# A change to a kernel

A Trainium2 kernel in raw Bass. Each change is traced through the code before it is run; then its result is given, and at the end why.

## The inputs

The reference program's inputs, by name, type and shape:

~~~text
x: float32 [64, 64, 256]
ctx_2048: float32 [64, 64, 256]
mask_BxS2_ff1: float32 [64, 64]
g_xattn: float32 [2]
g_ffn: float32 [2]
L0_xattn_Wq: float32 [64, 64]
L0_xattn_bq: float32 [64]
L0_xattn_Wk: float32 [64, 64]
L0_xattn_bk: float32 [64]
L0_xattn_Wv: float32 [64, 64]
L0_xattn_bv: float32 [64]
L0_xattn_Wo: float32 [64, 64]
L0_xattn_bo: float32 [64]
L0_ffn_router_w: float32 [256, 8]
L0_ffn_gate_proj: float32 [8, 256, 128]
L0_ffn_up_proj: float32 [8, 256, 128]
L0_ffn_down_proj: float32 [8, 128, 256]
L1_xattn_Wq: float32 [256, 256]
L1_xattn_bq: float32 [256]
L1_xattn_Wk: float32 [256, 256]
L1_xattn_bk: float32 [256]
L1_xattn_Wv: float32 [256, 256]
L1_xattn_bv: float32 [256]
L1_xattn_Wqf: float32 [64, 16]
L1_xattn_Wkf: float32 [64, 16]
L1_xattn_Wo: float32 [256, 256]
L1_xattn_bo: float32 [256]
L1_ffn_ln_w: float32 [256]
L1_ffn_ff_ln_w: float32 [256]
L1_ffn_wq: float32 [256, 2048]
L1_ffn_wk: float32 [256, 512]
L1_ffn_wv: float32 [256, 512]
L1_ffn_wo: float32 [2048, 256]
L1_ffn_wg: float32 [256, 16]
L1_ffn_w1: float32 [16, 256, 256]
L1_ffn_w3: float32 [16, 256, 256]
L1_ffn_w2: float32 [16, 256, 256]
~~~

## The kernel

This version passes the check below. Parts that the changes do not touch are left out, as marked.

~~~python
from contextlib import ExitStack
import numpy as np
import concourse.bass as bass
from concourse import mybir
fp32 = mybir.dt.float32
fp32r = mybir.dt.float32r
ALU = mybir.AluOpType
ACT = mybir.ActivationFunctionType
AX = mybir.AxisListType.X
BATCH, SEQ, DIM = 64, 64, 256
ROWS = BATCH * SEQ
PART = 128
TILES = ROWS // PART
# ... lines 14 to 20 left out
        self.live = not isinstance(k, int) or 0 <= self.n < TILES
    def plus(self, d):
        return Tile(self.k, self.c + d)
def past(eng, sem, count):
    if not (isinstance(count, int) and count <= 0):
        eng.wait_ge(sem, count)
# ... lines 27 to 32 left out
def stage_softmax_attention(nc, x_in, x_out, ctx, c):
    HEADS, GROUPS, KC, T, HALF, PAIRS = 16, 4, 8, 256, 2, 8
# ... lines 35 to 37 left out
    sb = lambda n, s, d=fp32: st.enter_context(nc.sbuf_tensor("soft_" + n, s, d))
    sem = lambda n: nc.alloc_semaphore("soft_" + n)
    with st:
# ... lines 41 to 44 left out
        ident_f, ident = sb("ident_f", [PART, PART]), sb("ident", [PART, PART], fp32r)
# ... lines 46 to 56 left out
        top = sb("top", [PART, 2, HALF, PART], fp32r)
        peak = sb("peak", [PART, 2, T], fp32r)
        vaug = sb("vaug", [PART, 4, HALF, HEADS, 32])
        prob = sb("prob", [PART, 4, 2, 2 * T])
# ... lines 61 to 69 left out
        const_in, zeroed, gate_ready, shift_ready = sem("const_in"), sem("zeroed"), sem("gate"), sem("shift")
        ident_ready, rep_init, bias_mm = sem("ident"), sem("rep_init"), sem("bias_mm")
# ... lines 72 to 78 left out
        b_ready, prob_ready, pv_done, o_out = sem("b"), sem("prob"), sem("pv"), sem("o_out")
# ... lines 80 to 86 left out
        live = lambda n: 0 <= n < TILES
# ... lines 88 to 90 left out
        with nc.Block() as block:
            @block.sync
            def _(sp):
                for dst, src in ((w_in, c["sa_w_in"]), (w_out, c["sa_w_out"]), (cos_t, c["sa_cos"]),
                                 (sin_t, c["sa_sin"]), (cols, c["sa_cols"]), (ident_f, c["ident"])):
                    sp.dma_start(dst[:], src).then_inc(const_in, 16)
# ... lines 97 to 105 left out
                sp.wait_ge(zeroed, 6)
# ... lines 107 to 137 left out
            def _(pool):
                pool.memset(half_neg[:], -0.5).then_inc(zeroed, 1)
                pool.memset(roped[:], 0.0).then_inc(zeroed, 1)
                pool.memset(blank[:], 0.0).then_inc(zeroed, 1)
                pool.memset(top[:].bitcast(fp32), 0.0).then_inc(zeroed, 1)
                pool.memset(vaug[:], 0.0).then_inc(zeroed, 1)
                pool.wait_ge(zeroed, 5)
                pool.memset(vaug[:, :, :, :, KC:2 * KC], 1.0).then_inc(zeroed, 1)
                pool.wait_ge(zeroed, 6)
                pool.wait_ge(rep_init, 1)
                for i in every:
# ... lines 149 to 168 left out
                    if live(n):
# ... lines 170 to 173 left out
                        pool.tensor_tensor(roped[:], by_cos[:], by_sin[:], ALU.add).then_inc(roped_ready, 1)
                        pool.wait_ge(hi_ready, n + 1)
                        pool.tensor_tensor(parts[:, n % 2, 0:4:2, :], roped[:].rearrange("p (n t) -> p n t", n=2),
                                           parts[:, n % 2, 1:4:2, :].bitcast(fp32), ALU.subtract).then_inc(lo_ready, 1)
# ... lines 178 to 182 left out
            def _(act):
                act.wait_ge(const_in, 16 * NCONST)
                act.wait_ge(zeroed, 6)
# ... lines 186 to 189 left out
                def exp(i, k):
                    if live(i):
                        act.wait_ge(b_ready, PAIRS * i + k + 1)
                        past(act, pv_done, GROUPS * i + k // 2 - 1)
                        act.activation(prob[:, k % 4, :, :], p_b[:].rearrange("p (h s) -> p h s", h=2), ACT.Exp
                                       ).then_inc(prob_ready, 1)
# ... lines 196 to 240 left out
            def _(dve):
                dve.wait_ge(const_in, 16 * NCONST)
                dve.wait_ge(zeroed, 6)
                dve.tensor_copy(ident[:], ident_f[:]).then_inc(ident_ready, 1)
# ... lines 245 to 248 left out
                def rope(n, rotated):
# ... lines 250 to 254 left out
                    for s in range(2):
                        b = 2 * s + int(rotated)
                        dve.scalar_tensor_tensor(out=out[:, s * T:(s + 1) * T], in0=p_x[1][:, s * T:(s + 1) * T],
                                                 scalar=cols[:, b:b + 1], in1=table[:, s * T:(s + 1) * T],
                                                 op0=ALU.add, op1=ALU.mult).then_inc(done, 1)
# ... lines 260 to 271 left out
                for i in every:
# ... lines 273 to 288 left out
                    if live(new):
                        dve.wait_ge(rstd_ready, new + 1)
                        past(dve, qkrot_ready, new - 1)
                        dve.tensor_scalar(xn[:, new % 2, :], xt[:, new % RING, :], mv[:, 0:1], rstd[:],
                                          ALU.subtract, ALU.mult).then_inc(xn_ready, 1)
# ... lines 294 to 302 left out
            def _(pe):
                pe.wait_ge(const_in, 16 * NCONST)
# ... lines 305 to 336 left out
                def values(i, g):
                    if not live(i):
                        return
                    pe.wait_ge(prob_ready, PAIRS * i + 2 * g + 2)
# ... lines 341 to 441 left out
CHUNK = 512
# ... lines 443 to 449 left out
def stage_experts(nc, name, x_in, x_out, w_gate, w_up, w_down, c, EXPERTS, HIDDEN, TOP, norm, skip=None):
    KC = DIM // PART
# ... lines 452 to 467 left out
    sem = lambda n: nc.alloc_semaphore(f"{name}_{n}")
    xs_rows = c["moe_rows"]
    ys_rows = [nc.dram_tensor(f"{name}_ys_rows{h}", (SLOTS, DIM), fp32, kind="Internal").ap() for h in range(HALVES)]
    with st:
        def sb(n, s, d=fp32, of=st):
            return of.enter_context(nc.sbuf_tensor(f"{name}_{n}", s, d))
# ... lines 474 to 489 left out
        ident, router = sb("ident", [PART, PART]), sb("router", [PART, KC, EXPERTS])
# ... lines 491 to 508 left out
        p_s, p_rank, p_count, p_map = p_y, p_gu[0], p_gu[1], p_at[0]
        const_in, zeroed, gate_ready = sem("const_in"), sem("zeroed"), sem("gate")
# ... lines 511 to 514 left out
        t_ready, ht_ready, s_ready, score_out = sem("t"), sem("ht"), sem("s"), sem("score_out")
# ... lines 516 to 532 left out
        with nc.Block() as block:
            @block.sync
            def _(sp):
# ... lines 536 to 548 left out
                for dst, src in consts:
                    sp.dma_start(dst[:], src).then_inc(const_in, 16)
# ... lines 551 to 588 left out
            def _(pool):
                pool.memset(score[:], LOWEST).then_inc(zeroed, 1)
                pool.memset(taken[:], LOWEST).then_inc(zeroed, 1)
                for r in run:
                    pool.memset(r[:], 0.0).then_inc(zeroed, 1)
                pool.memset(half_neg[:], -0.5).then_inc(zeroed, 1)
                pool.wait_ge(zeroed, 5)
# ... lines 596 to 625 left out
            def _(act):
                act.wait_ge(const_in, 16 * NCONST)
                act.activation(gate[:], g_col[:], ACT.Tanh).then_inc(gate_ready, 1)
                act.wait_ge(zeroed, 5)
                def keep(j):
                    act.wait_ge(s_ready, j + 1)
# ... lines 632 to 635 left out
                def scores(h):
# ... lines 637 to 673 left out
            def _(dve):
                stats_done, routed, sums = Ticks(), Ticks(), Ticks()
                dve.wait_ge(zeroed, 5)
                dve.wait_ge(const_in, 16 * NCONST)
# ... lines 678 to 697 left out
                def scale(g):
                    dve.wait_ge(rstd_ready, g + 1)
                    for t in range(GRP * g, GRP * (g + 1)):
# ... lines 701 to 703 left out
                        else:
                            dve.tensor_scalar(hn[:, t, :], hn[:, t, :], mv[:, t, 0:1], rstd[:, t:t + 1],
                                              ALU.subtract, ALU.mult).then_inc(hn_ready, 1)
                def choose(h):
# ... lines 708 to 721 left out
                    dve.tensor_reduce(count[:], picked[:].rearrange("p t e -> p e t"), AX, ALU.add).then_inc(count_ready, 1)
                def share(h):
# ... lines 724 to 726 left out
                    dve.tensor_reduce(wsum[:], weight[:], AX, ALU.add).then_inc(route, routed.one())
# ... lines 728 to 737 left out
                def place(h):
# ... lines 739 to 743 left out
                    dve.tensor_reduce(blocks_of[:], above, AX, ALU.add).then_inc(route, routed.one())
# ... lines 745 to 747 left out
                    while d < EXPERTS:
                        dve.wait_ge(route, routed.n)
                        dve.tensor_tensor(run[1 - now][:, PAD:], run[now][:, PAD:],
                                          run[now][:, PAD - d:PAD + EXPERTS - d], ALU.add).then_inc(route, routed.one())
                        now, d = 1 - now, 2 * d
                    dve.wait_ge(route, routed.n)
                    dve.tensor_tensor(base[:], run[now][:, PAD:], blocks_of[:], ALU.subtract).then_inc(route, routed.one())
# ... lines 755 to 758 left out
                    dve.tensor_reduce(passed[:], ended[:], AX, ALU.add).then_inc(passed_ready, 1)
# ... lines 760 to 771 left out
                def match(h):
                    same = left[:, :, 0:EXPERTS]
                    for k in range(TOP):
# ... lines 775 to 779 left out
                        dve.tensor_reduce(wk[:, HT * h:HT * (h + 1), k], same, AX, ALU.add).then_inc(route, routed.one())
# ... lines 781 to 790 left out
                place(0)
# ... lines 792 to 795 left out
                for e in range(EXPERTS):
                    dve.wait_ge(whi_ready, e + 1)
                    dve.tensor_tensor(w_lo[:, e, :, :], raw[:, e % RAWS, :, :], w_hi[:, e, :, :].bitcast(fp32), ALU.subtract
                                      ).then_inc(wlo_ready, 1)
                choose(1)
                place(1)
                share(1)
                match(1)
                def combine(t):
                    dve.wait_ge(xd_in[t % 3], (32 if norm == "rms" else 16) * (t // 3 + 1))
                    dve.wait_ge(yg_in[t % 2], 16 * TOP * (t // 2 + 1))
                    row = xd[:, t % 3, :]
                    for k in range(TOP):
                        past(dve, added, sums.n if k else 0)
                        op = dve.scalar_tensor_tensor(out=row, in0=yg[:, t % 2, k, :], scalar=wk[:, t, k:k + 1], in1=row,
                                                      op0=ALU.mult, op1=ALU.add)
                        if norm == "layer" and k == TOP - 1:
# ... lines 813 to 815 left out
                    if norm == "rms":
                        dve.wait_ge(gate_ready, 1)
                        dve.wait_ge(added, sums.n)
                        dve.scalar_tensor_tensor(out=row, in0=row, scalar=gate[:], in1=sk[:, t % 3, :],
                                                 op0=ALU.mult, op1=ALU.add).then_inc(final, 1)
                for b in range(-2, ALL + 1):
                    if b + 2 < ALL:
                        dve.wait_ge(xhi_ready, b + 3)
                        past(dve, gu_mm, b + 1)
                        dve.tensor_tensor(xt_lo[:, b % 2, :, :], p_t[b % 2][:, 0:DIM].rearrange("p (k t) -> p k t", k=KC),
                                          xt_hi[:, b % 2, :, :].bitcast(fp32), ALU.subtract).then_inc(xlo_ready, 1)
# ... lines 827 to 837 left out
                    if t is not None:
# ... lines 839 to 842 left out
            def _(pe):
                pe.wait_ge(const_in, 16 * NCONST)
                def route_scores(j):
                    pe.wait_ge(ht_ready, j + 1)
                    past(pe, score_out, j - 1)
                    for t in range(2):
                        for k in range(KC):
                            mm = pe.matmul(p_s[j % 2][:, t * EXPERTS:(t + 1) * EXPERTS],
                                           ht[:, t * DIM + k * PART:t * DIM + (k + 1) * PART], router[:, k, :],
                                           start=(k == 0), stop=(k == KC - 1))
                    mm.then_inc(s_ready, 1)
                def scores(h):
                    for j in range(PAIRS * h, PAIRS * (h + 1)):
                        pe.wait_ge(hn_ready, 2 * j + 2)
                        past(pe, ht_ready, j - 1)
                        for t in range(2):
                            for k in range(KC):
                                mm = pe.transpose(p_t[j % 2][:, t * DIM + k * PART:t * DIM + (k + 1) * PART],
                                                  hn[:, 2 * j + t, k * PART:(k + 1) * PART], ident[:])
# ... lines 862 to 865 left out
                def ranks(h):
# ... lines 867 to 870 left out
                    for t in range(HT - 1):
                        rest = HT - 1 - t
                        mm = pe.matmul(ranks_[:, t + 1:, :], ones[:],
                                       picked[:, t:t + 1, :].to_broadcast([PART, rest, EXPERTS]),
# ... lines 875 to 877 left out
                    pe.matmul(p_map[0:1, 0:BLOCKS], passed[:], ident[:, 0:BLOCKS], start=True, stop=True
                              ).then_inc(map_ready, 1)
                scores(0)
                ranks(0)
                scores(1)
# ... lines 883 to 886 left out
                def turn_rows(b):
                    pe.wait_ge(xs_in[b % 3], 16 * (b // 3 + 1))
                    past(pe, xlo_ready, b - 1)
                    for k in range(KC):
                        mm = pe.transpose(p_t[b % 2][:, k * PART:(k + 1) * PART], xs[:, b % 3, k * PART:(k + 1) * PART],
                                          ident[:])
# ... lines 893 to 903 left out
                def turn_act(b):
                    pe.wait_ge(act_ready, b + 1)
                    past(pe, at_ready, b - 1)
                    for m in range(MC):
                        mm = pe.transpose(p_at[b % 2][:, m * PART:(m + 1) * PART],
                                          act_f[:, b % 2, m * PART:(m + 1) * PART], ident[:])
# ... lines 910 to 931 left out
def _layout_experts(a):
# ... lines 933 to 935 left out
    return {"ident": np.eye(128, dtype=f),
# ... lines 937 to 942 left out
def stage_linear_attention(nc, x_in, x_out, ctx, c):
    KC, TPC, HEADS, HC, F = 2, CHUNK // PART, 16, 16, 64
    PAIRS, HALF = HEADS // 2, 4
# ... lines 946 to 948 left out
    sb = lambda n, s, d=fp32: st.enter_context(nc.sbuf_tensor(f"la_{n}", s, d))
    sem = lambda n: nc.alloc_semaphore(f"la_{n}")
    with st:
# ... lines 952 to 954 left out
        ident, cols, mask = sb("ident", [PART, PART]), sb("cols", [PART, 8]), sb("mask", [PART, TILES])
# ... lines 956 to 961 left out
        t_hi, t_lo = (sb(n, [PART, 2, 2, KC, CHUNK], fp32r) for n in ("t_hi", "t_lo"))
        qk_hi, qk_lo = (sb(n, [PART, 2, 4, CHUNK], fp32r) for n in ("qk_hi", "qk_lo"))
        qf = sb("qf", [PART, 2, PAIRS, CHUNK])
# ... lines 965 to 970 left out
        bank = lambda n: st.enter_context(nc.psum_tensor(f"la_{n}", [PART, CHUNK], fp32))
        p_t, p_k, p_v, p_kv, p_q, p_y = (bank(n) for n in ("ptt", "pk", "pv", "pkv", "pq", "py"))
        p_p = [bank(f"pp{i}") for i in range(2)]
        const_in, zeroed, gate_ready = sem("const_in"), sem("zeroed"), sem("gate")
# ... lines 975 to 986 left out
        def live(ch):
            return not isinstance(ch.k, int) or 0 <= ch.n < CHUNKS
# ... lines 989 to 1007 left out
        with nc.Block() as block:
            @block.sync
            def _(sp):
                for dst, name in ((raw, "la_w"), (w_out, "la_w_out"), (ident, "ident"), (cols, "la_cols"),
                                  (mask, "la_mask"), (bv, "la_bv"), (bo, "la_bo")):
                    sp.dma_start(dst[:], c[name]).then_inc(const_in, 16)
# ... lines 1014 to 1034 left out
            def _(pool):
                pool.memset(half_neg[:], -0.5).then_inc(zeroed, 1)
                pool.memset(vb[:], 0.0).then_inc(zeroed, 1)
                pool.memset(kv[:], 0.0).then_inc(zeroed, 1)
                pool.wait_ge(zeroed, 3)
                for b in range(2):
                    pool.memset(vb[64 * b:64 * b + 64, :, :, b, :, HC:E], 1.0).then_inc(zeroed, 1)
# ... lines 1042 to 1048 left out
            def _(act):
                act.wait_ge(const_in, 16 * 7)
# ... lines 1051 to 1083 left out
            def _(dve):
                dve.wait_ge(const_in, 16 * 7)
                dve.wait_ge(whi_ready, 1)
                dve.tensor_tensor(w_lo[:], raw[:], w_hi[:].bitcast(fp32), ALU.subtract).then_inc(wlo_ready, 1)
                dve.wait_ge(gate_ready, 1)
                dve.wait_ge(zeroed, 5)
# ... lines 1090 to 1098 left out
                def normalise(ch):
                    dve.wait_ge(rstd_ready, ch.n + 1)
                    past(dve, t_ready, TPC * ch.n)
                    for t in range(TPC):
                        dve.tensor_scalar(hn[:, t, :], rows[:, ch.slot, 0, t, :], mv[:, t, 0:1], rstd[:, t:t + 1],
                                          ALU.subtract, ALU.mult).then_inc(hn_ready, 1)
                def chunk_step(ch):
                    new = ch.plus(1)
                    for t in range(TPC):
                        now, r1, r2, r4 = Row(ch, t), Row(ch, t - 1), Row(ch, t - 2), Row(ch, t - 4)
                        for half in range(2):
                            if now.live:
                                dve.wait_ge(kf_mm, 2 * now.n + half + 1)
                                past(dve, kv_mm, 2 * (now.n - 1))
                                dve.tensor_scalar(kf[:, now.slot, half * CHUNK:(half + 1) * CHUNK], p_k[:], 0.0,
                                                  mask[:, bass.ds(now.n, 1)], ALU.max, ALU.mult).then_inc(kf_ready, 1)
# ... lines 1115 to 1121 left out
                            if now.live and half == 0:
                                dve.wait_ge(v_mm, now.n + 1)
                                for b in range(2):
                                    p = slice(64 * b, 64 * b + 64)
                                    dve.tensor_tensor(vb[p, now.slot, :, b, :, 0:HC],
                                                      p_v[p, 0:DIM].rearrange("p (a h e) -> p a h e", a=PAIRS, h=2),
                                                      bv[p].rearrange("p (a h e) -> p a h e", a=PAIRS, h=2), ALU.add
# ... lines 1129 to 1131 left out
                            for m in due(t, half, *TRANSPOSE) if live(new) else ():
                                dve.wait_ge(thi_ready, TPC * new.n + m + 1)
                                at = slice(m * PART, (m + 1) * PART)
                                dve.tensor_tensor(t_lo[:, new.slot, :, :, at],
                                                  p_t[:].rearrange("p (x k t) -> p x k t", x=2, k=KC),
                                                  t_hi[:, new.slot, :, :, at].bitcast(fp32), ALU.subtract
                                                  ).then_inc(tlo_ready, 1)
                            for m in due(t, half, *QK) if live(new) else ():
                                dve.wait_ge(qkhi_ready, 4 * new.n + m + 1)
                                dve.scalar_tensor_tensor(out=qk_lo[:, new.slot, m, :], in0=p_p[m % 2][:],
                                                         scalar=cols[:, m:m + 1],
                                                         in1=qk_hi[:, new.slot, m, :].bitcast(fp32),
                                                         op0=ALU.add, op1=ALU.subtract).then_inc(qklo_ready, 1)
                            if r4.live and half == 1:
# ... lines 1146 to 1148 left out
                                dve.tensor_tensor(y[:], p_y[:, DIM:2 * DIM], bo[:], ALU.add).then_inc(y_ready, 1)
                                dve.wait_ge(y_ready, r4.n + 1)
                                dve.wait_ge(xr_s[r4.slot], 16 * (r4.turn + 1))
                                dve.scalar_tensor_tensor(out=xo[:, r4.slot, :], in0=y[:], scalar=gate[:],
                                                         in1=xr[:, r4.slot, :], op0=ALU.mult, op1=ALU.add).then_inc(xo_ready, 1)
                            if r2.live:
# ... lines 1155 to 1165 left out
                                for p, src in batches:
                                    dve.tensor_tensor(on[p, r2.slot, half * PART:(half + 1) * PART].rearrange("p (a h e) -> p a h e", a=HALF, h=2),
                                                      src[:, :, :, 0:HC],
                                                      rden[p, :, :].unsqueeze(3).to_broadcast([64, HALF, 2, HC]),
# ... lines 1170 to 1172 left out
            def _(pe):
                pe.wait_ge(const_in, 16 * 7)
                pe.wait_ge(wlo_ready, 1)
                pe.wait_ge(zeroed, 5)
# ... lines 1177 to 1188 left out
                def chunk_step(ch):
                    new = ch.plus(1)
                    for t in range(TPC):
                        now, r1, r2, r3, r4 = (Row(ch, t - d) for d in range(5))
                        for half in range(2):
                            if now.live:
# ... lines 1195 to 1198 left out
                                products(p_k[:], [(qk_hi[:, ch.slot, 2 + half, tok], qk_lo[:, ch.slot, 2 + half, tok],
                                                   w_hi[:, WFK:WFK + CHUNK], w_lo[:, WFK:WFK + CHUNK])]
# ... lines 1201 to 1221 left out
                            for m in due(t, half, *TRANSPOSE) if live(new) else ():
# ... lines 1223 to 1226 left out
                                for k in range(KC):
                                    at = slice(k * PART, (k + 1) * PART)
                                    pe.transpose(p_t[:, k * PART:(k + 1) * PART], hn[:, m, at], ident[:])
                                    mm = pe.transpose(p_t[:, DIM + k * PART:DIM + (k + 1) * PART],
                                                      rows[:, new.slot, 1, m, at], ident[:])
# ... lines 1232 to 1267 left out
                        if r3.live:
# ... lines 1269 to 1271 left out
                            for k in range(KC):
                                mm = pe.transpose(p_y[:, k * PART:(k + 1) * PART],
                                                  on[:, r3.slot, k * PART:(k + 1) * PART], ident[:])
                            mm.then_inc(ot_mm, 1)
                program(pe, chunk_step)
def _layout_linear_attention(a):
# ... lines 1278 to 1291 left out
    mask = np.ascontiguousarray(np.asarray(a["mask_BxS2_ff1"]).reshape(TILES, PART).T)
    return {"la_w": np.ascontiguousarray(np.concatenate([block(wq.T), block(wk.T), block(wv.T)] + feats, 1)),
            "la_w_out": np.ascontiguousarray(wo.T.reshape(2, PART, DIM).transpose(1, 0, 2)),
            "la_cols": cols, "la_mask": mask, "la_bv": np.tile(bv, (PART, 1)), "la_bo": np.tile(bo, (PART, 1)),
            "ident": np.eye(PART, dtype=f)}
QHEADS, KVHEADS, HD, RQ = 32, 8, 64, 4
def stage_causal_attention(nc, x_in, z_out, c):
    KC, PAIRS, TPC, M5 = 2, 4, CHUNK // PART, RQ + 1
    PIECE = 1024
    WQ, WK, WV, WO, WEND = 0, 4096, 5120, 6144, 10240
    PIECES = WEND // PIECE
    UNITS = CHUNKS * PAIRS
    STEPS = 2 * UNITS
    SPC = 2 * PAIRS
    st = ExitStack()
    sb = lambda n, s, d=fp32: st.enter_context(nc.sbuf_tensor(f"ca_{n}", s, d))
# ... lines 1308 to 1315 stand in the diff
        stats, mv = sb("stats", [PART, TPC, 6]), sb("mv", [PART, TPC, 2])
        var_eps, rstd = sb("var_eps", [PART, TPC]), sb("rstd", [PART, TPC])
        hn = sb("hn", [PART, TPC, DIM])
        ht_hi, ht_lo = (sb(n, [PART, 2, KC, CHUNK], fp32r) for n in ("ht_hi", "ht_lo"))
        q_f, q_swap = sb("q_f", [PART, 2, CHUNK]), sb("q_swap", [PART, 2, CHUNK])
        qk = sb("qk", [PART, 2, M5, CHUNK])
        qk_flat = qk[:].rearrange("p s m t -> p (s m t)")
        RAWS = 2 * M5 * CHUNK // PIECE
        raw = [qk_flat[:, n * PIECE:(n + 1) * PIECE] for n in range(RAWS)]
        v, vs = (sb(n, [PART, 2, TPC, KVHEADS * HD]) for n in ("v", "vs"))
        sm = sb("sm", [PART, 2, 2 * CHUNK])
        top, sums, rsum = (sb(n, [PART, 16]) for n in ("top", "sums", "rsum"))
        pt = sb("pt", [PART, 2, CHUNK])
        ot_hi, ot_lo = (sb(n, [PART, 2, RQ, 2 * PART], fp32r) for n in ("ot_hi", "ot_lo"))
# ... lines 1330 to 1336 stand in the diff
        stat, square, var_ready, rstd_ready = sem("stat"), sem("square"), sem("var"), sem("rstd")
        z_ready, hn_ready = sem("z"), sem("hn")
        t_ready, hthi_ready, htlo_ready = sem("t"), sem("hthi"), sem("htlo")
        pp_ready, qf_ready, cos_done, sin_done = sem("pp"), sem("qf"), sem("cos"), sem("sin")
# ... lines 1341 to 1347 stand in the diff
        y_ready, zn_ready = sem("y"), sem("zn")
        stored = [sem(f"stored{i}") for i in range(2)]
        NCONST = 7
        def step_of(n):
            return n // SPC, n % SPC
        live = lambda n: 0 <= n < STEPS
# ... lines 1354 to 1359 left out
        def fresh(n, place):
            ch, j = step_of(n)
            return ch + 1 if j == place and 0 <= ch + 1 < CHUNKS else None
        with nc.Block() as block:
            @block.sync
            def _(sp):
                for dst, name in ((ident, "ident"), (mask, "ca_mask"), (cos_q, "ca_cos_q"),
                                  (sin_q, "ca_sin_q"), (cos_k, "ca_cos_k"), (sin_k, "ca_sin_k"),
                                  (norm_w, "ca_norm_w")):
                    sp.dma_start(dst[:], c[name]).then_inc(const_in, 16)
# ... lines 1370 to 1381 left out
                for n in steps:
# ... lines 1383 to 1390 left out
                    new = fresh(n, 7)
                    if new is not None:
                        sp.wait_ge(v_ready, TPC * (new + 1))
                        past(sp, pv_ready, SPC * (new - 1))
                        for h in range(2):
                            sp.dma_start(vs[HD * h:HD * h + HD, new % 2, :, :], v[HD * (1 - h):HD * (1 - h) + HD, new % 2, :, :]
# ... lines 1397 to 1402 left out
                    new = fresh(n, 2)
                    if new is not None and new >= 1:
# ... lines 1405 to 1408 left out
            def _(pool):
                pool.memset(half_neg[:], -0.5).then_inc(zeroed, 1)
                pool.wait_ge(zeroed, 1)
                def root(ch, norm):
                    pool.wait_ge(var_ready, 2 * ch + norm)
                    pool.tensor_tensor(rstd[:], var_eps[:], half_neg[:], ALU.pow).then_inc(rstd_ready, 1)
                def add(u, m):
                    p = M5 * u + m
                    pool.wait_ge(cos_done, p + 1)
                    pool.wait_ge(sin_done, p + 1)
                    pool.tensor_tensor(qk[:, u % 2, m, :], qk[:, u % 2, m, :], q_swap[:, p % 2, :], ALU.add
                                       ).then_inc(qk_ready, 1)
                for n in steps:
                    new = fresh(n, 3)
                    if new is not None:
                        root(new, 1)
                    new = fresh(n, 4)
# ... lines 1426 to 1431 stand in the diff
                        pool.wait_ge(rsum_ready, n + 1)
                        probs = sm[:, n % 2, :].rearrange("p (g k) -> p g k", k=SEQ)
                        pool.tensor_tensor(probs, probs, rsum[:].unsqueeze(2).to_broadcast([PART, 16, SEQ]), ALU.mult
                                           ).then_inc(pn_ready, 1)
                    for u, m in now[1:]:
                        add(u, m)
            @block.scalar
            def _(act):
                for n in range(PIECES):
                    act.wait_ge(raw_in[n % RAWS], 16 * (n // RAWS + 1))
                    act.activation(w_hi[:, n * PIECE:(n + 1) * PIECE], raw[n % RAWS], ACT.Copy).then_inc(whi_ready, 1)
                def fetch(u, m):
# ... lines 1444 to 1453 left out
                for n in steps:
# ... lines 1455 to 1458 left out
                    if live(n):
                        act.wait_ge(sm_ready, n + 1)
                        act.activation(sm[:, n % 2, :], sm[:, n % 2, :], ACT.Exp).then_inc(prob_ready, 1)
# ... lines 1462 to 1466 left out
                    new = fresh(n, 5)
                    if new is not None:
# ... lines 1469 to 1472 left out
                    for place in (6, 7):
                        new = fresh(n, place)
                        if new is not None:
                            for t in (2 * place - 12, 2 * place - 11):
# ... lines 1477 to 1481 left out
                    if live(n - 1):
                        for rho in range(2):
                            act.wait_ge(pv_ready, n)
                            past(act, y_ready, n - 2)
                            act.activation(ot_hi[:, (n - 1) % 2, rho:RQ:2, :].rearrange("p r (t q) -> p r t q", t=2),
                                           p_o[rho][:].rearrange("p (t r q) -> p r t q", t=2, r=2), ACT.Copy
                                           ).then_inc(othi_ready, 1)
# ... lines 1489 to 1496 stand in the diff
                    dve.tensor_tensor(w_lo[:, at], raw[n % RAWS], w_hi[:, at].bitcast(fp32), ALU.subtract
                                      ).then_inc(wlo_ready, 1)
                def statistics(ch, norm):
                    at = 4 * TPC * ch + 2 * TPC * (norm - 1)
                    if norm == 1:
# ... lines 1502 to 1511 left out
                    if norm == 2:
                        dve.tensor_tensor(var_eps[:], mv[:, :, 0], mv[:, :, 0], ALU.mult).then_inc(square, 1)
                        dve.wait_ge(square, 2 * ch + 1)
                        dve.tensor_tensor(var_eps[:], var_eps[:], var, ALU.add).then_inc(square, 1)
# ... lines 1516 to 1518 left out
                def normalise(ch, norm):
                    dve.wait_ge(rstd_ready, 2 * ch + norm)
                    for t in range(TPC):
                        rows = z[:, ch % 2, t, :]
                        if norm == 1:
                            dve.tensor_scalar(rows, rows, mv[:, t, 0:1], rstd[:, t:t + 1],
                                              ALU.subtract, ALU.mult).then_inc(z_ready, 1)
# ... lines 1526 to 1530 left out
                def rope(u, m, swapped_halves):
# ... lines 1532 to 1536 left out
                    else:
                        dve.wait_ge(qf_ready, p + 1)
                        src, tab, out, done = q_f[:, s, :], (cos_q, cos_k), qk[:, u % 2, m, :], cos_done
                        if m == 0:
                            past(dve, s_ready, 2 * (u - 1))
                    dve.tensor_tensor(out.rearrange("p (b s) -> p b s", s=SEQ), src.rearrange("p (b s) -> p b s", s=SEQ),
                                      tab[int(m == RQ)][:].unsqueeze(1).to_broadcast([PART, CHUNK // SEQ, SEQ]),
                                      ALU.mult).then_inc(done, 1)
                for n in steps:
                    ch, j = step_of(n)
                    now = projected(n)
# ... lines 1548 to 1560 stand in the diff
                        dve.wait_ge(prob_ready, n + 1)
                        dve.tensor_reduce(sums[:], groups(sm[:, n % 2, :]), AX, ALU.add).then_inc(sum_ready, 1)
                        dve.wait_ge(sum_ready, n + 1)
                        past(dve, pn_ready, n)
                        dve.reciprocal(rsum[:], sums[:]).then_inc(rsum_ready, 1)
                    for u, m in now[0:1]:
# ... lines 1567 to 1569 left out
                    if j < 2 and 1 <= ch <= CHUNKS:
# ... lines 1571 to 1573 left out
                        dve.tensor_tensor(rows, p_y[h][:].rearrange("p (t d) -> p t d", t=2), rows, ALU.add
                                          ).then_inc(zn_ready, 1)
                    for place, norm in ((3, 1), (4, 2)):
                        new = fresh(n, place)
                        if new is not None:
                            statistics(new, norm)
# ... lines 1580 to 1583 left out
                    for place, norm in ((3, 1), (4, 2)):
                        new = fresh(n, place)
                        if new is not None:
                            normalise(new, norm)
                    new = fresh(n, 5)
                    if new is not None:
                        for h in range(2):
                            dve.wait_ge(hthi_ready, 2 * new + h + 1)
                            at = slice(2 * h * PART, (2 * h + 2) * PART)
                            dve.tensor_tensor(ht_lo[:, new % 2, :, at], p_t[:].rearrange("p (k t) -> p k t", k=KC),
                                              ht_hi[:, new % 2, :, at].bitcast(fp32), ALU.subtract).then_inc(htlo_ready, 1)
                    if live(n - 1):
                        for rho in range(2):
                            dve.wait_ge(othi_ready, 2 * (n - 1) + rho + 1)
                            at = ot_hi[:, (n - 1) % 2, rho:RQ:2, :].rearrange("p r (t q) -> p r t q", t=2)
                            dve.tensor_tensor(ot_lo[:, (n - 1) % 2, rho:RQ:2, :].rearrange("p r (t q) -> p r t q", t=2),
                                              p_o[rho][:].rearrange("p (t r q) -> p r t q", t=2, r=2), at.bitcast(fp32),
                                              ALU.subtract).then_inc(otlo_ready, 1)
                    for u, m in now[2:]:
                        rope(u, m, True)
# ... lines 1604 to 1610 stand in the diff
                        mm = pe.matmul(out, x, y, start=start and n == 0, stop=stop and n == len(todo) - 1)
                    return mm
                def project(u, m):
                    p = M5 * u + m
                    ch, kp = u // PAIRS, u % PAIRS
                    if p == 0:
# ... lines 1617 to 1622 left out
                    if m == RQ - 1 and kp == 0:
                        pe.wait_ge(v_ready, TPC * ch + 2)
                    width = QHEADS * HD if m < RQ else KVHEADS * HD
                    at = WQ + (RQ * kp + m) * PART if m < RQ else WK + kp * PART
# ... lines 1627 to 1630 left out
                def project_values(ch, t):
# ... lines 1632 to 1635 left out
                    tok = slice(t * PART, (t + 1) * PART)
                    products(p_p[:], [(ht_hi[:, ch % 2, k, tok], ht_lo[:, ch % 2, k, tok],
                                       w_hi[:, WV + k * CHUNK:WV + (k + 1) * CHUNK],
                                       w_lo[:, WV + k * CHUNK:WV + (k + 1) * CHUNK])
                                      for k in range(KC)]).then_inc(v_mm, 1)
                def score(n):
# ... lines 1642 to 1651 stand in the diff
                            for s in range(2):
                                for b in range(2):
# ... lines 1654 to 1660 stand in the diff
                        return
                    pe.wait_ge(pn_ready, n + 1)
                    past(pe, pt_ready, 2 * n + t)
                    past(pe, htlo_ready, min(2 * ((n + 1) // SPC + ((n + 1) % SPC > 5)), 2 * CHUNKS) if t == 0 else 0)
                    for s in range(2):
                        for r in range(2):
                            at = s * CHUNK + t * 2 * PART + r * PART
                            mm = pe.transpose(p_t[:, (2 * s + r) * PART:(2 * s + r + 1) * PART],
                                              sm[:, n % 2, at:at + PART], ident[:])
                    mm.then_inc(pt_mm, 1)
                def values(n):
# ... lines 1672 to 1680 left out
                    for t in range(2):
                        for b in range(2):
                            for rho in range(2):
                                for s in range(2):
                                    rows, at = slice(HD * rho, HD * rho + HD), (2 * kp + s) * HD
                                    quarter = lambda a: a.rearrange("p (t r b q) -> p t r b q", t=2, r=2, b=2)
                                    mm = pe.matmul(quarter(p_o[rho][HD * s:HD * s + HD, :])[:, t, :, b, :],
                                                   (v if rho == b else vs)[rows, ch % 2, 2 * h + t, at:at + HD],
                                                   pt[rows, t, :].rearrange("p (s r b q) -> p s r b q", s=2, r=2, b=2)[:, s, :, b, :],
                                                   start=True, stop=True, tile_position=(HD * rho, HD * s))
                    mm.then_inc(pv_ready, 1)
                def project_out(n, t):
# ... lines 1693 to 1701 left out
                    mm = products(p_y[h][:, t * DIM:(t + 1) * DIM],
                                  [(ot_hi[:, n % 2, r, tok], ot_lo[:, n % 2, r, tok],
                                    w_hi[:, WO + (RQ * kp + r) * DIM:WO + (RQ * kp + r + 1) * DIM],
                                    w_lo[:, WO + (RQ * kp + r) * DIM:WO + (RQ * kp + r + 1) * DIM]) for r in range(RQ)],
# ... lines 1706 to 1708 left out
                for n in steps:
# ... lines 1710 to 1720 left out
                    new = fresh(n, 5)
                    if new is not None:
                        for h in range(2):
# ... lines 1724 to 1726 left out
                            for t in range(2):
                                for k in range(KC):
                                    mm = pe.transpose(p_t[:, k * DIM + t * PART:k * DIM + (t + 1) * PART],
                                                      hn[:, 2 * h + t, k * PART:(k + 1) * PART], ident[:])
                            mm.then_inc(t_ready, 1)
                    project_out(n - 2, 0)
                    for place in (6, 7):
                        new = fresh(n, place)
                        if new is not None:
                            for t in (2 * place - 12, 2 * place - 11):
# ... lines 1737 to 1739 left out
def _layout_causal_attention(a):
    f = np.float32
    half = HD // 2
    inv = f(1.0) / f(150000.0) ** (np.arange(half, dtype=f) / f(half))
    ang = (np.arange(SEQ, dtype=f)[:, None] * inv).T
    cos = np.tile(np.cos(ang).astype(f), (4, 1))
    sin = np.tile(np.concatenate([-np.sin(ang), np.sin(ang)]).astype(f), (2, 1))
    scale = f(1 / np.sqrt(HD))
    mask = np.tile(np.where(np.tril(np.ones((64, 64), bool)), 0, -1e30).astype(f), (2, 1))
    wq, wk, wv, wo = (np.asarray(a[f"L1_ffn_w{n}"]) for n in "qkvo")
    block = lambda w: w.reshape(2, PART, -1).transpose(1, 0, 2).reshape(PART, -1)
    wq = wq.reshape(DIM, 4, 2, RQ, HD).transpose(0, 1, 3, 2, 4).reshape(DIM, -1)
    wo = wo.reshape(4, 2, RQ, HD, DIM).transpose(0, 2, 1, 3, 4).reshape(16, PART, DIM).transpose(1, 0, 2)
    w = np.concatenate([block(wq), block(wk), block(wv), wo.reshape(PART, -1)], 1)
    return {"ca_w": np.ascontiguousarray(w), "ca_mask": mask, "ca_cos_q": cos * scale,
            "ca_sin_q": sin * scale, "ca_cos_k": cos, "ca_sin_k": sin,
            "ca_norm_w": np.tile(np.asarray(a["L1_ffn_ln_w"]), (PART, 1)), "ident": np.eye(PART, dtype=f)}
# ... lines 1757 to 1770 left out
def kernel(**inputs):
# ... lines 1772 to 1789 left out
    return r.results[0]["out_0"].reshape(BATCH, SEQ, DIM)
~~~

## The check

Each version is built for the chip and then run in the instruction-level simulator with its race detector on. The run must end, and the outputs must be finite and agree with the reference within bounds. A version can fail by a data race, a semaphore race, a deadlock, NaN or inf, wrong values, a read of memory that it has not written, or a refusal by the build. The simulator fills memory that was never written with NaN and refuses most reads of bytes that still belong to an earlier tile.

## Change 1, to the kernel above

~~~diff
--- before.py
+++ after.py
@@ -1308,8 +1308,7 @@
     sem = lambda n: nc.alloc_semaphore(f"ca_{n}")
     with st:
         w_hi, w_lo = (sb(n, [PART, WEND], fp32r) for n in ("w_hi", "w_lo"))
-        ident, ident_r = sb("ident", [PART, PART]), sb("ident_r", [PART, PART], fp32r)
-        mask, mask_r = sb("mask", [PART, SEQ]), sb("mask_r", [PART, SEQ], fp32r)
+        ident, mask = sb("ident", [PART, PART]), sb("mask", [PART, SEQ])
         cos_q, sin_q, cos_k, sin_k = (sb(n, [PART, SEQ]) for n in ("cos_q", "sin_q", "cos_k", "sin_k"))
         norm_w, half_neg = sb("norm_w", [PART, DIM]), sb("half_neg", [PART, TPC])
         z = sb("z", [PART, 2, TPC, DIM])
@@ -1330,7 +1329,7 @@
         bank = lambda n, w=1: st.enter_context(nc.psum_tensor(f"ca_{n}", [PART, w * CHUNK], fp32))
         p_s, p_p, p_t = bank("ps", 2), bank("pp"), bank("p_t")
         p_o, p_y = [bank(f"po{i}") for i in range(2)], [bank(f"py{i}") for i in range(2)]
-        const_in, zeroed, const_r = sem("const_in"), sem("zeroed"), sem("const_r")
+        const_in, zeroed = sem("const_in"), sem("zeroed")
         raw_in = [sem(f"raw{i}") for i in range(RAWS)]
         whi_ready, wlo_ready = sem("whi"), sem("wlo")
         x_loaded = [sem(f"x{i}") for i in range(2)]
@@ -1341,7 +1340,8 @@
         swapped = [sem(f"swap{i}") for i in range(2)]
         qk_ready, v_mm, v_ready = sem("qk"), sem("v_mm"), sem("v")
         vs_in = [sem(f"vs{i}") for i in range(2)]
-        s_ready, top_ready, sm_ready, prob_ready = sem("s"), sem("top"), sem("sm"), sem("prob")
+        s_ready, masked_ready, top_ready = sem("s"), sem("masked"), sem("top")
+        sm_ready, prob_ready = sem("sm"), sem("prob")
         sum_ready, rsum_ready, pn_ready = sem("sum"), sem("rsum"), sem("pn")
         pt_mm, pt_ready = sem("pt_mm"), sem("pt")
         pv_ready, othi_ready, otlo_ready = sem("pv"), sem("othi"), sem("otlo")
@@ -1426,6 +1426,11 @@
                     if new is not None:
                         root(new, 2)
                     now = projected(n)
+                    if live(n):
+                        pool.wait_ge(top_ready, n + 1)
+                        scores = sm[:, n % 2, :].rearrange("p (g k) -> p g k", k=SEQ)
+                        pool.tensor_tensor(scores, scores, top[:].unsqueeze(2).to_broadcast([PART, 16, SEQ]), ALU.subtract
+                                           ).then_inc(sm_ready, 1)
                     for u, m in now[0:1]:
                         add(u, m)
                     if live(n):
@@ -1489,8 +1494,6 @@
             @block.vector
             def _(dve):
                 dve.wait_ge(const_in, 16 * NCONST)
-                dve.tensor_copy(ident_r[:], ident[:]).then_inc(const_r, 1)
-                dve.tensor_copy(mask_r[:], mask[:]).then_inc(const_r, 1)
                 for n in range(PIECES):
                     dve.wait_ge(whi_ready, n + 1)
                     at = slice(n * PIECE, (n + 1) * PIECE)
@@ -1548,13 +1551,13 @@
                     groups = lambda a: a.rearrange("p (g k) -> p g k", k=SEQ)
                     if live(n):
                         dve.wait_ge(s_ready, n + 1)
-                        past(dve, sm_ready, n)
-                        dve.tensor_reduce(top[:], groups(p_s[:]), AX, ALU.max).then_inc(top_ready, 1)
-                        dve.wait_ge(top_ready, n + 1)
                         past(dve, pt_mm, 2 * (n - 1))
                         dve.tensor_tensor(groups(sm[:, n % 2, :]), groups(p_s[:]),
-                                          top[:].unsqueeze(2).to_broadcast([PART, 16, SEQ]), ALU.subtract
-                                          ).then_inc(sm_ready, 1)
+                                          mask[:].unsqueeze(1).to_broadcast([PART, 16, SEQ]), ALU.add
+                                          ).then_inc(masked_ready, 1)
+                        dve.wait_ge(masked_ready, n + 1)
+                        past(dve, sm_ready, n)
+                        dve.tensor_reduce(top[:], groups(sm[:, n % 2, :]), AX, ALU.max).then_inc(top_ready, 1)
                     for u, m in now[0:1]:
                         rope(u, m, False)
                     if live(n):
@@ -1604,7 +1607,6 @@
             @block.tensor
             def _(pe):
                 pe.wait_ge(const_in, 16 * NCONST)
-                pe.wait_ge(const_r, 2)
                 def products(out, pairs, start=True, stop=True):
                     todo = [xy for lh, ll, rh, rl in pairs for xy in ((lh, rh), (lh, rl), (ll, rh))]
                     for n, (x, y) in enumerate(todo):
@@ -1642,10 +1644,7 @@
                     u, h = n // 2, n % 2
                     if h == 0:
                         pe.wait_ge(qk_ready, M5 * (u + 1))
-                    past(pe, sm_ready, n)
-                    for s in range(2):
-                        pe.matmul(p_s[:, s * CHUNK:(s + 1) * CHUNK].rearrange("p (g k) -> p g k", k=SEQ), ident_r[:],
-                                  mask_r[:].unsqueeze(1).to_broadcast([PART, 8, SEQ]), start=True, stop=False)
+                    past(pe, masked_ready, n)
                     for t in range(2):
                         for r in range(RQ):
                             at = (t * RQ + r) * SEQ
@@ -1654,7 +1653,7 @@
                                     rows, tok = slice(HD * s, HD * s + HD), (2 * h + t) * PART + b * SEQ
                                     mm = pe.matmul(p_s[SEQ * b:SEQ * b + SEQ, s * CHUNK + at:s * CHUNK + at + SEQ],
                                                    qk[rows, u % 2, r, tok:tok + SEQ], qk[rows, u % 2, RQ, tok:tok + SEQ],
-                                                   start=False, stop=(t == 1 and r == RQ - 1), tile_position=(HD * s, SEQ * b))
+                                                   start=True, stop=True, tile_position=(HD * s, SEQ * b))
                     mm.then_inc(s_ready, 1)
                 def turn(n, t):
                     if not live(n):
~~~

### Trace

1. The hunks in order.
   - 1308: `ident_r` and `mask_r` go; `ident` and `mask` stay in fp32.
   - 1330: semaphore `const_r` goes.
   - 1341: semaphore `masked_ready` is new.
   - 1426: Pool gains the wait `top_ready >= n + 1` and an in-place `sm - top` that increments `sm_ready`. It stands after both `root` calls and before the first `add`.
   - 1489: the two DVE copies into `ident_r` and `mask_r` go.
   - 1548: DVE adds `mask` to `p_s` into `sm[:, n % 2, :]`, increments `masked_ready`, then reduces `sm` into `top`.
   - 1604: PE loses `wait_ge(const_r, 2)`.
   - 1642: the mask matmuls go, and PE waits on `masked_ready` instead of `sm_ready`.
   - 1654: the score matmuls become `start=True, stop=True`.

2. Removed names. The `const_r` wait and both its increments leave together, and so do the matmuls that read `ident_r` and `mask_r`. `mask` is loaded by `sp.dma_start(dst[:], c[name]).then_inc(const_in, 16)`, and DVE begins with `dve.wait_ge(const_in, 16 * NCONST)`, seven loads for NCONST = 7. The new read of `mask` is covered.

3. PSUM flags. Does a `start=True` per 64x64 block damage another block? `p_s` is two banks of 512 fp32. Half s writes bank s, since the column is `s * CHUNK + at`, with `at` from 0 to 448. Block b writes partitions 64b to 64b+63, which is two whole quadrants. Each start clears has_written bits over its bank and quadrants, but the Trainium skill's PSUM page says bits are cleared, not data. No block receives a second matmul, so nothing is lost. Row tile `HD * s` always goes with bank s, so two row tiles never write one bank. The 8 x 2 x 2 writes cover all 128 partitions and 1024 columns, so DVE reads no unwritten element.

4. Reuse of `p_s`. Its only visible reader is now the DVE add. Score(n) waits `masked_ready >= n`: for n = 1 that is the add of step 0, for n = 2 the add of step 1, for the last n = 63 the add of step 62. The reduction reads `sm`, not `p_s`, so the earlier release holds.

5. Reuse of `sm` and `top`. At n = 2 the add overwrites `sm` slot 0 after `past(dve, pt_mm, 2 * (n - 1))`, that is 2, which are both turns of step 0. Those follow `pn_ready >= 1`, so the exp, the sum and the product of step 0 are done. `top` is rewritten after `sm_ready >= n`, the Pool subtraction of step n-1, its last reader. The reduction waits `masked_ready >= n + 1`, so its same-engine read of `sm` is ordered. Pool waits `top_ready >= n + 1`, which the reduction raises after reading `sm`, so the in-place write follows that read. Act waits `sm_ready >= n + 1`. These data orders close.

6. Operands. Pool reads and writes `sm` and `top`, both SBUF fp32; neither is PSUM. `[PART, 16]` broadcast to `[PART, 16, SEQ]` matches 1024 columns. The DVE add has one PSUM input and one SBUF input. SBUF use shrinks, since two tensors leave.

7. Program order on Pool at a step. It runs `root(new, 1)` if `fresh(n, 3)`, `root(new, 2)` if `fresh(n, 4)`, then the new subtraction, then add, product and adds. Can `root` wait for something that needs this step's subtraction? `root` does `pool.wait_ge(var_ready, 2 * ch + norm)`. The value comes from `statistics(new, norm)` in the DVE loop. Within the same DVE step that call stands after:
   `dve.wait_ge(prob_ready, n + 1)`, the sum, the reciprocal, a rope and the `j < 2` output.
   `prob_ready` comes from Act after `act.wait_ge(sm_ready, n + 1)`, and `sm_ready` is now incremented only by Pool.

8. Prologue trip n = -5: ch = -1, j = 3, new = 0. `live(-5)` is false, so DVE has no `prob_ready` wait and reaches `statistics(0, 1)`. Pool gets `var_ready >= 1`. At n = -4 it gets `var_ready >= 2` likewise. No blockage.

9. Trips n = 0, 1, 2: j is neither 3 nor 4, so no `root` is called. Pool subtracts once `top` is ready, leaving `sm_ready` at 1, 2, 3. The exps follow and DVE moves on. The adds after the subtraction need only the ropes as before, and DVE's top reduction does not wait on a later Pool item. These steps appear able to finish.

10. Trip n = 3: ch = 0, j = 3, and `fresh(3, 3)` returns 1, since CHUNKS is 8 (4096 rows in chunks of 512).
    - Pool: `root(1, 1)` waits `var_ready >= 3`. Chunk 0 has given only 2.
    - DVE: step 3 is live. It adds the mask, reduces `top` (`top_ready` 4), then waits `prob_ready >= 4`. `statistics(1, 1)` lies below that wait.
    - Act: exp of step 3 waits `sm_ready >= 4`; the value is 3.
    - Pool: the fourth `sm_ready` increment is below its `root` wait.
    The ring is Pool root, DVE statistics, DVE prob wait, Act exp, Pool subtraction, Pool root.

11. Could the ring be broken by hidden lines? The increments of `var_ready` are in left-out lines (1516 to 1518 fit). The wait's own count, `2 * ch + norm`, fixes one per statistics call, and the printed call for (1, 1) occurs only at place 3. Before the change DVE subtracted by itself and so reached statistics without anything from Pool in the same trip; Pool's remaining product wait on `rsum_ready` is raised above statistics, so no ring existed then.

12. Weighing. Flags, slot reuse, operands and removed constants all close. The ring at n = 3 depends on no timing, since each queue is in program order; n = 4 with `root(1, 2)` has the same shape. No race was found in steps 0 to 2 that would come earlier. The forecast is a hang in the fourth score step of the causal stage.

Verdict before the run: it deadlocks (chance of passing: 3 in 100).

### Result

The version deadlocked.

~~~text
DeadlockException: Deadlock detected!
simulate(): machine quiescent with 9 timeline(s) still parked — deadlock:
  Core 0: ACT waits for PL, PL waits for DVE, DVE waits for ACT.
  The program has branches, so an instruction said to be still to come may never run.
  Core 0: ACT is stuck at I-22268 (Activation, kernel.py:1466): ca_sm (Sem134) is 3 and must be >= 4. PL I-21444 (TensorTensor, kernel.py:1432) would add 1, but comes 1 instruction after I-21442, where PL is stuck; 60 more instructions would add to it.
  Core 0: PL is stuck at I-21442 (TensorTensor, kernel.py:1414): ca_var (Sem113) is 2 and must be >= 3. DVE I-23993 (TensorScalarPtr, kernel.py:1521) would add 1, but comes 13 instructions after I-23974, where DVE is stuck; 13 more instructions would add to it.
  Core 0: DVE is stuck at I-23974 (TensorReduce, kernel.py:1565): ca_prob (Sem135) is 3 and must be >= 4. ACT I-22268 (Activation, kernel.py:1466) would add 1, but ACT is stuck at it; 60 more instructions would add to it.
  Core 0: PE is stuck at I-26228 (EventSemaphore, just before kernel.py:1686): ca_pt (Sem140) is 5 and must be >= 6. ACT I-22275 (Activation, kernel.py:1458) would add 1, but comes 4 instructions after I-22268, where ACT is stuck; 122 more instructions would add to it.
  Core 0: SP is stuck at I-20428 (EventSemaphore, just before kernel.py:1389): ca_qf (Sem121)
~~~

## Trying a fix

Step 10 found it: Pool waits for `ca_var` 3 at 2, DVE for `ca_prob` 4 at 3, Act for `ca_sm` 4 at 3. The repair must put Pool's subtraction before both `root` calls; step 12 names the norm 2 case.

~~~diff
--- before.py
+++ after.py
@@ -1420,4 +1420,9 @@
                                        ).then_inc(qk_ready, 1)
                 for n in steps:
+                    if live(n):
+                        pool.wait_ge(top_ready, n + 1)
+                        scores = sm[:, n % 2, :].rearrange("p (g k) -> p g k", k=SEQ)
+                        pool.tensor_tensor(scores, scores, top[:].unsqueeze(2).to_broadcast([PART, 16, SEQ]), ALU.subtract
+                                           ).then_inc(sm_ready, 1)
                     new = fresh(n, 3)
                     if new is not None:
@@ -1427,9 +1432,4 @@
                         root(new, 2)
                     now = projected(n)
-                    if live(n):
-                        pool.wait_ge(top_ready, n + 1)
-                        scores = sm[:, n % 2, :].rearrange("p (g k) -> p g k", k=SEQ)
-                        pool.tensor_tensor(scores, scores, top[:].unsqueeze(2).to_broadcast([PART, 16, SEQ]), ALU.subtract
-                                           ).then_inc(sm_ready, 1)
                     for u, m in now[0:1]:
                         add(u, m)
~~~

Pool now raises `sm_ready` after `top_ready` alone, so the exp, the sum and `statistics` can follow, and `root` then finds its count. DVE reduces `top` before it reaches `statistics`, so the earlier Pool wait closes no new ring. No count or buffer changes. What remains is a fault that the hang hid in later steps, perhaps through a left-out wait; the slot and PSUM orders traced for `sm`, `top` and `p_s` make that unlikely. Chance of passing: 92 in 100.

The patched version passed the check.

The check passes, so the hang at n = 3 is gone and no later fault shows, at n = 4 either; the patched version was not run on a chip. The patch cures the fault and keeps the whole change. The word "must" in the forecast was too strong: any order that takes one of the three blocked waits out from above the increment that the next engine needs would break this ring, and moving the subtraction is the one that was tried. It adds no order beyond what the waits demand: in these trips `statistics` already stands below the `prob_ready` wait, so `root` could not get its count before the subtraction.

## Why change 1 failed

Each engine meets its waits in program order, so a wait holds back every increment below it on that queue. The rule comes from the code, and the message confirms it. Before the change DVE subtracted by itself, so neither Act's exp nor `statistics` needed Pool to get past the same trip's `root`. A chip would hang too: the Trainium skill's page on debugging hangs lists unsatisfiable semaphore waits as a cause.

The trace in hindsight. Steps 7 and 10 decided it, and they hold. Step 11 rested partly on left-out lines for where `var_ready` rises; the message settles that, since the DVE instruction that would raise it comes 13 instructions after DVE's blocked wait. Step 9 said only that steps 0 to 2 "appear able to finish"; `ca_prob` at 3 shows that their exps completed. Step 12's second ring, `root(1, 2)` at n = 4, was not reached, because n = 3 stops first. The patched version puts the subtraction above that call as well, so it does not have that ring.

To carry over. When work moves to another engine's in-order queue, list every wait that stands above its new place there. For each, check whether what the wait counts needs, through any chain, the increment that the moved work now makes. Check the moved work's own waits in the same way against every increment below them. Do this for each kind of trip in which the work and a conditional wait such as `root` both run: at n = -5 `root` runs alone and is harmless, and n = 3 is the first trip with both.
